# A change to a kernel

A Trainium2 kernel in raw Bass. Each change is traced through the code before it is run; then its result is given, and at the end why.

## The inputs

From the reference program:

~~~python
kernel_name = 'mk_vit_tower_d1_tok_img1024_r4_6f4315'
~~~

The reference program's inputs, by name, type and shape:

~~~text
x: float32 [64, 3, 96, 96]
L0_tok_W: float32 [256, 768]
L0_tok_b: float32 [256]
L0_tok_cls_token: float32 [1, 1, 256]
L0_tok_pos_embedding: float32 [1, 37, 256]
L0_attn_Wq: float32 [256, 256]
L0_attn_Wk: float32 [256, 256]
L0_attn_Wv: float32 [256, 256]
L0_attn_Wo: float32 [256, 256]
L0_attn_bo: float32 [256]
L0_ffn_router_w: float32 [64, 256]
L0_ffn_w_gate: float32 [64, 256, 192]
L0_ffn_w_up: float32 [64, 256, 192]
L0_ffn_w_down: float32 [64, 192, 256]
L0_ffn_ws_gate_up: float32 [256, 384]
L0_ffn_ws_down: float32 [192, 256]
~~~

## The kernel

This version passes the check below. Parts that the changes do not touch are left out, as marked.

~~~python
from contextlib import ExitStack
import concourse.bass as bass
from concourse import mybir
F32 = mybir.dt.float32
BF16 = mybir.dt.bfloat16
U32 = mybir.dt.uint32
I32 = mybir.dt.int32
ALU = mybir.AluOpType
ACT = mybir.ActivationFunctionType
AX = mybir.AxisListType.X
P = 128
BANK = 512
IMAGES, CH, SIDE, PATCH = 64, 3, 96, 16
PS = SIDE // PATCH
NP = PS * PS
S = NP + 1
D = 256
KD = D // P
H, HD = 16, 16
GI = 3
R = GI * S
# ... lines 22 to 27 stand in the diff
E, TOPK, F, CAP = 64, 8, 192, 128
FC, FP = 2, F // 2
SLOTS = E * CAP
ROW = D + E
NEG = -1e30
EPS = 1e-5
PAIR_ROWS = 2 * GI * CH * PS
PT_C = 2 * GI * S
HALF = 2
XCH = CH * HALF
RING = 20
EW = 2 * KD * F + FC * D
class Group:
    def __init__(self, b, c):
        self.q = 2 * b + c
        self.u = c % 2
        self.pair = b + c // 2
        last = isinstance(self.q, int) and self.q == GROUPS - 1
        self.images = IMAGES - GI * (GROUPS - 1) if last else GI
        self.rows = self.images * S
def vit_kernel(nc, x, W, b, cls, pos, Wq, Wk, Wv, Wo, bo, router_w, w_gate, w_up, w_down, ws_gate_up, ws_down, out):
    ctx = ExitStack()
    with ctx:
        def sb(name, shape, dt=F32):
            return ctx.enter_context(nc.sbuf_tensor(name, shape, dt))
        def sem(name):
            return ctx.enter_context(nc.semaphore(name))
# ... lines 55 to 58 left out
        before = sb("before", [P, R], BF16)
        ones = sb("ones", [P, R], BF16)
        headmask = sb("headmask", [P, HC])
        third = sb("third", [P, PC, PH])
        tri = sb("tri", [P, GI, S])
        causal = sb("causal", [P, S])
# ... lines 65 to 77 left out
        rT = sb("rT", [P, KD, E])
        wsgu = sb("wsgu", [P, KD, 2 * F])
        wsd = sb("wsd", [FP, FC, D])
        xraw = sb("xraw", [PAIR_ROWS, PATCH * SIDE])
        xw = sb("xw", [PAIR_ROWS, PS, PATCH * PATCH])
        pT = sb("pT", [P, XCH, PT_C])
        h = [sb(f"h{u}", [P, D]) for u in range(2)]
        hb = [sb(f"hb{u}", [P, D]) for u in range(2)]
        st1 = sb("st1", [P, 6])
        mv1 = sb("mv1", [P, 2])
        ve1 = sb("ve1", [P, 1])
        rs1 = sb("rs1", [P, 1])
# ... lines 90 to 95 stand in the diff
        mx = sb("mx", [P, H])
        sx = sb("sx", [P, H, S])
        prob = sb("prob", [P, H * S])
        probT = sb("probT", [P, PC, R])
        ctxsum = sb("ctxsum", [P, PC * PH, VW])
        rden = sb("rden", [P, H])
        cx = sb("cx", [P, H, HD])
        cxT = sb("cxT", [P, KD, R])
        h2 = [sb(f"h2{u}", [P, D]) for u in range(2)]
        st2 = sb("st2", [P, 6])
        mv2 = sb("mv2", [P, 2])
        ve2 = sb("ve2", [P, 1])
# ... lines 108 to 116 left out
        earlier = [sb(f"earlier{u}", [P, E], BF16) for u in range(2)]
# ... lines 118 to 133 left out
        xrow = [t.rearrange(dims)[:, c * ROW:(c + 1) * ROW] for t, dims in
                ((wT[:, :, :], "p a b -> p (a b)"), (kz[:, :, :, :], "p a b c -> p (a b c)")) for c in range(4)]
# ... lines 136 to 140 left out
        ps = ctx.enter_context(nc.psum_tensor("ps", [P, 8, BANK], F32))
# ... lines 142 to 159 left out
        wT_copied = sem("wT_copied")
        patches_turned = sem("patches_turned")
        patches_copied = sem("patches_copied")
        embedded = sem("embedded")
        h_ready = sem("h_ready")
        hb_ready = sem("hb_ready")
        ln1_stats = sem("ln1_stats")
        ln1_mean = sem("ln1_mean")
        ln1_var = sem("ln1_var")
        ln1_rstd = sem("ln1_rstd")
        xn_ready = sem("xn_ready")
        xn_turned = sem("xn_turned")
# ... lines 172 to 185 stand in the diff
        sum_a = sem("sum_a")
        sum_b = sem("sum_b")
        sum_ready = sem("sum_ready")
        rden_ready = sem("rden_ready")
        cx_ready = sem("cx_ready")
        cx_turned = sem("cx_turned")
        cxT_ready = sem("cxT_ready")
        wo_done = sem("wo_done")
        h2_ready = sem("h2_ready")
        ln2_stats = sem("ln2_stats")
        ln2_mean = sem("ln2_mean")
        ln2_var = sem("ln2_var")
# ... lines 198 to 246 left out
        PAIRS = GROUPS // 2
        EPAIRS = E // 2
        def x_pair(pair, images):
            rows = images * CH * PS
# ... lines 251 to 266 left out
        def _(sp):
# ... lines 268 to 270 left out
            for i in range(GI):
                sp.dma_start(posb[S * i:S * i + S, :], pos[0, :, :]).then_inc(pos_landed, 16)
                sp.dma_start(posadd[S * i:S * i + 1, :], cls[0, :, :]).then_inc(pos_landed, 16)
                sp.dma_start(posadd[S * i + 1:S * i + S, :],
                             b.rearrange("(o d) -> o d", o=1).broadcast_to([NP, D])).then_inc(pos_landed, 16)
# ... lines 276 to 278 left out
            sp.dma_start(bo_sb[0:R, :], bo.rearrange("(o d) -> o d", o=1).broadcast_to([R, D])).then_inc(bo_landed, 16)
# ... lines 280 to 285 left out
            def load_x(pair, images=2 * GI):
                sp.wait_ge(x_sorted, pair)
                sp.dma_start(*x_pair(pair, images)).then_inc(x_landed, 16)
# ... lines 289 to 302 left out
            sp.dma_start(acc[1].rearrange("(a p) c -> p a c", p=FP),
                         zero[0:FP, 0:D].unsqueeze(1).broadcast_to([FP, (T + P) // FP, D])).then_inc(rows_cleared, 16)
# ... lines 305 to 319 left out
            for q in range(2 * PAIRS - 5, GROUPS):
# ... lines 321 to 342 left out
        def _(pool):
# ... lines 344 to 352 left out
            step(pool.memset(headmask[:, :], 1.0))
# ... lines 354 to 367 left out
            step(pool.affine_select(out=headmask[:, :], in_=headmask[:, :], compare_op=ALU.is_ge, fill=0.0, base=0,
                                    pattern=[[-HD, HC]], channel_multiplier=1))
            step(pool.affine_select(out=third[:, :, :], in_=third[:, :, :], compare_op=ALU.is_ge, fill=0.0, base=0,
                                    pattern=[[0, PC], [-S, PH]], channel_multiplier=1))
            step(pool.affine_select(out=tri[:, :, :], in_=tri[:, :, :], compare_op=ALU.is_ge, fill=NEG, base=0,
                                    pattern=[[-S, GI], [-1, S]], channel_multiplier=1))
            done()
            step(pool.affine_select(out=headmask[:, :], in_=headmask[:, :], compare_op=ALU.is_ge, fill=0.0,
                                    base=HD - 1, pattern=[[HD, HC]], channel_multiplier=-1))
            step(pool.affine_select(out=third[:, :, :], in_=third[:, :, :], compare_op=ALU.is_ge, fill=0.0,
                                    base=S - 1, pattern=[[0, PC], [S, PH]], channel_multiplier=-1))
# ... lines 379 to 382 left out
            def add_bo(g):
# ... lines 384 to 388 left out
                pool.tensor_tensor(hb[g.u][0:g.rows, :], h[g.u][0:g.rows, :], bo_sb[0:g.rows, :],
                                   ALU.add).then_inc(hb_ready, 1)
# ... lines 391 to 401 left out
            def turn(b, c):
                here = 2 * b + c
                known = isinstance(here, int)
                if not known or 0 <= here - 1 < GROUPS:
                    rstd(Group(b, c - 1), ve2, rs2, ln2_var, ln2_rstd)
                if not known or here + 1 < GROUPS:
# ... lines 408 to 410 left out
                if not known or 0 <= here - 2 < GROUPS:
                    if known and here == 2:
# ... lines 413 to 419 left out
            for i in range(GROUPS - 3, GROUPS + 2):
# ... lines 421 to 428 left out
            def add(c):
                pool.indirect_dma_start(
                    acc[c % 2], bass.IndirectOffsetOnAxis(ap=tok[c % 8][:, :].bitcast(U32), axis=0),
                    ysc[c % 4][:, :], None, compute_op=ALU.add,
                ).then_inc(added[c % 2], 16)
            def step_two(e, c):
                known = isinstance(e, int)
                u = (c - 1) % 2
                if not known or e >= 1:
                    pool.wait_ge(ysc_ready, e)
                if not known or e >= 3:
                    pool.wait_ge(added[u], 8 * (e - 1 - u))
                pool.wait_ge(tok_ready, e + 5 if not known else min(e + 5, E))
                if not known or e + 5 < E:
                    take_tok(e + 5, c + 5)
                if not known or e >= 1:
                    add(c - 1)
                if not known or e + 4 < E:
# ... lines 447 to 465 left out
        def _(act):
            def sort_x(pair, images):
                rows = images * CH * PS
# ... lines 469 to 471 left out
                nc.scalar.activation(xw[0:rows, :, :].rearrange("p w (i j) -> p w i j", i=PATCH),
                                     xraw[0:rows, :].rearrange("p (i w j) -> p w i j", i=PATCH, w=PS),
                                     ACT.Copy).then_inc(x_sorted, 1)
            sort_x(0, 2 * GI)
            for n in range(4):
                act.wait_ge(wT_turned, n + 1)
                if n < 3:
                    nc.scalar.activation(wT[:, 2 * n:2 * n + 2, :].rearrange("p a b -> p (a b)"),
                                         ps[:, n, 0:2 * D], ACT.Copy).then_inc(wT_copied, 1)
                else:
                    nc.scalar.activation(rT[:, :, :].rearrange("p a b -> p (a b)"), ps[:, n, 0:KD * E],
                                         ACT.Copy).then_inc(wT_copied, 1)
            def copy_patches(pair, n, images):
                half, w3 = n // 2, n % 2
                act.wait_ge(patches_turned, 4 * pair + n + 1)
                if not (isinstance(pair, int) and pair == 0):
                    act.wait_ge(embedded, 2 * pair)
                rows = images * CH * PS
                src = ps[:, 7, 0:3 * rows].rearrange("p (w b c r) -> p b c r w", w=3, b=images, c=CH)
                for c in range(CH):
                    dst = pT[:, c * HALF + half, :].rearrange("p (b s) -> p b s", s=S)[:, 0:images, 1:S].rearrange(
                        "p b (r w) -> p b r w", r=PS)
                    ins = nc.scalar.activation(dst[:, :, :, 3 * w3:3 * w3 + 3], src[:, :, c, :, :], ACT.Copy)
                ins.then_inc(patches_copied, 1)
            def copy_xnT(g):
                act.wait_ge(xn_turned, g.q + 1)
                if not (isinstance(g.q, int) and g.q == 0):
                    act.wait_ge(v_done, g.q)
                for k in range(KD):
                    src = ps[:, 1, k * R:k * R + g.rows].rearrange("p (i s) -> p i s", s=S)
                    ins = nc.scalar.activation(xnT[:, k, 0:g.images, :, :],
# ... lines 503 to 520 stand in the diff
                act.wait_ge(cx_turned, g.q + 1)
                if not (isinstance(g.q, int) and g.q == 0):
                    act.wait_ge(wo_done, g.q)
                nc.scalar.activation(cxT[:, :, 0:g.rows], ps[:, 1, 0:KD * R].rearrange("p (k r) -> p k r", k=KD)[:, :, 0:g.rows],
                                     ACT.Copy).then_inc(cxT_ready, 1)
            def copy_xn2T(g):
                act.wait_ge(xn2_turned, g.q + 1)
                if not (isinstance(g.q, int) and g.q == 0):
# ... lines 529 to 540 stand in the diff
                    act.wait_ge(pv_done, g.q)
                a = ps[:, 2, 0:3 * R].rearrange("p (k r) -> p k r", k=3)
                z = ps[:, 3, 0:3 * R].rearrange("p (k r) -> p k r", k=3)
                nc.scalar.activation(probT[0:R, 0:3, 0:g.rows], a[0:R, :, 0:g.rows], ACT.Copy)
                nc.scalar.activation(probT[0:R, 3:5, 0:g.rows], z[0:R, 0:2, 0:g.rows], ACT.Copy)
                nc.scalar.activation(probT[0:S, 5, 0:g.rows], z[0:S, 2, 0:g.rows], ACT.Copy).then_inc(probT_ready, 1)
            def route_exp(g):
                act.wait_ge(shifted_ready, g.q + 1)
                if not (isinstance(g.q, int) and g.q == 0):
                    act.wait_ge(em_ready, g.q)
                nc.scalar.activation(ex[0:g.rows, :], shifted[0:g.rows, :], ACT.Exp).then_inc(ex_ready, 1)
            def shared_tanh(g):
# ... lines 553 to 555 left out
                nc.scalar.activation(th[:, :, 0:g.rows], ps[0:FP, 0, 0:2 * R].rearrange("p (k r) -> p k r", k=2)[:, :, 0:g.rows],
                                     ACT.Tanh, scale=0.5).then_inc(tanh_ready, 1)
            def turn(b, c):
                here = 2 * b + c
                known = isinstance(here, int)
                front = not known or here + 1 < GROUPS
                mid = not known or 0 <= here < GROUPS
                back = not known or 0 <= here - 1 < GROUPS
                pair = b + (c + 1) // 2
                images = 2 * GI
                if isinstance(pair, int):
                    images = min(images, IMAGES - 2 * GI * pair)
                turning = c % 2 == 1 and images > 0 and front
                if turning:
# ... lines 570 to 589 stand in the diff
                    sort_x(pair + 1, 2 * GI if not known else min(2 * GI, IMAGES - 2 * GI * (pair + 1)))
            act.wait_ge(consts_made, CONSTS)
            act.wait_ge(masks_made, 4)
            for i in range(-1, 3):
                turn(0, i)
            with act.Fori(1, PAIRS - 2) as b:
                turn(b, 1)
                turn(b, 2)
            for i in range(GROUPS - 3, GROUPS + 1):
                turn(0, i)
            def copy_xT(e, u):
                act.wait_ge(row_turned, e + 1)
                if not isinstance(e, int) or e >= 2:
                    act.wait_ge(e_gu_done, e - 1)
                nc.scalar.activation(xT[u][:, :, :].rearrange("p k r -> p (k r)"), ps[:, 2 + u, 0:KD * P],
                                     ACT.Copy).then_inc(xT_ready, 1)
# ... lines 606 to 610 left out
            def copy_hT(e, u):
# ... lines 612 to 614 left out
                nc.scalar.activation(hT[u][:, :, :].rearrange("p k r -> p (k r)"), ps[0:FP, 4 + u, 0:FC * P],
                                     ACT.Copy).then_inc(hT_ready, 1)
# ... lines 617 to 630 left out
        def _(pe):
# ... lines 632 to 644 left out
            def turn_patches(pair, n, images):
                half, w3 = n // 2, n % 2
                rows = images * CH * PS
                if n == 0:
                    pe.wait_ge(x_sorted, pair + 1)
                    if not (isinstance(pair, int) and pair < 1):
                        pe.wait_ge(res_ready, 2 * pair - 2)
                else:
                    pe.wait_ge(patches_copied, 4 * pair + n)
                for w in range(3):
                    ins = nc.tensor.transpose(ps[:, 7, w * rows:(w + 1) * rows],
                                              xw[0:rows, 3 * w3 + w, half * P:(half + 1) * P], ident[0:rows, 0:rows])
                ins.then_inc(patches_turned, 1)
# ... lines 658 to 675 left out
            def turn_xn(g):
                pe.wait_ge(xn_ready, g.q + 1)
                if not (isinstance(g.q, int) and g.q < 2):
                    pe.wait_ge(xn2T_ready, g.q - 1)
                elif g.q == 1:
                    pe.wait_ge(xnT_ready, 1)
                turn_two(g, xn, xn_turned)
            def project_qk(g):
                if isinstance(g.q, int) and g.q == 0:
                    pe.wait_ge(qk_landed, 32)
                pe.wait_ge(xnT_ready, g.q + 1)
# ... lines 687 to 693 stand in the diff
                                               xnT[:, k, 0:g.images, 0, :], start=(k == 0), stop=(k == KD - 1))
                ins.then_inc(qk_done, 1)
            def project_v(g):
                if isinstance(g.q, int) and g.q == 0:
                    pe.wait_ge(v_landed, 16)
                if not (isinstance(g.q, int) and g.q == 0):
                    pe.wait_ge(probT_ready, g.q)
                for i in range(g.images):
                    for k in range(KD):
                        ins = nc.tensor.matmul(ps[0:R, 2 + i // 2, (i % 2) * D:(i % 2 + 1) * D],
                                               xnT[:, k, i, :, :].rearrange("p a s -> p (a s)"), wv[:, k, :],
                                               start=(k == 0), stop=(k == KD - 1))
                ins.then_inc(v_done, 1)
            def scores(g, c):
# ... lines 708 to 722 stand in the diff
                    ins = nc.tensor.transpose(ps[0:cols, 2 + c // 3, (c % 3) * R:(c % 3) * R + g.rows],
                                              prob[0:g.rows, c * PH * S:c * PH * S + cols], ident[0:g.rows, 0:g.rows])
# ... lines 725 to 731 stand in the diff
                    ins = nc.tensor.matmul(
                        ps[0:g.rows, 5 + c // 3, 0:GI * 3 * wide].rearrange("p (i c w) -> p i c w", i=GI, c=3)[
                            :, 0:g.images, c % 3, :],
                        probT[0:rows, c, 0:g.rows],
                        vz[0:rows, 0:g.images, c * PH:(c + 1) * PH, :].rearrange("p i h d -> p i (h d)"),
                        start=True, stop=True)
                ins.then_inc(pv_done, 1)
            def turn_cx(g):
                pe.wait_ge(cx_ready, g.q + 1)
                if isinstance(g.q, int) and g.q == GROUPS - 1:
                    pe.wait_ge(xnT_ready, GROUPS)
                else:
# ... lines 744 to 754 left out
                ins.then_inc(wo_done, 1)
            def turn_xn2(g):
                pe.wait_ge(xn2_ready, g.q + 1)
                pe.wait_ge(cxT_ready, g.q + 1)
                turn_two(g, xs[g.u], xn2_turned)
            def route(g):
                pe.wait_ge(xn2T_ready, g.q + 1)
                pe.wait_ge(h2_ready, g.q + 1)
                for k in range(KD):
                    ins = nc.tensor.matmul(ps[0:g.rows, 4, 0:E], xn2T[:, k, 0:g.rows], rT[:, k, :],
                                           start=(k == 0), stop=(k == KD - 1))
                ins.then_inc(router_done, 1)
# ... lines 767 to 777 stand in the diff
                                               xn2T[:, k, 0:g.rows], start=(k == 0), stop=(k == KD - 1))
                ins.then_inc(gu_done, 1)
            def shared_down(g):
                pe.wait_ge(hs_ready, g.q + 1)
                pe.wait_ge(h_ready, min(g.q + 3, GROUPS) if isinstance(g.q, int) else g.q + 3)
                for j in range(FC):
                    ins = nc.tensor.matmul(ps[0:g.rows, 7, 0:D], hs[:, j, 0:g.rows], wsd[:, j, :],
                                           start=(j == 0), stop=(j == FC - 1))
                ins.then_inc(down_done, 1)
            def places(g):
                pe.wait_ge(chosen_ready, g.q + 1)
                pe.wait_ge(earlier_ready, g.q + 1)
# ... lines 790 to 794 left out
            def turn(b, c):
                here = 2 * b + c
                known = isinstance(here, int)
                front = not known or here + 1 < GROUPS
                mid = not known or 0 <= here < GROUPS
                back = not known or 0 <= here - 1 < GROUPS
                pair = b + (c + 1) // 2
                images = 2 * GI
                if isinstance(pair, int):
                    images = min(images, IMAGES - 2 * GI * pair)
                turning = c % 2 == 1 and images > 0 and front
                if turning:
# ... lines 807 to 844 stand in the diff
                turn(b, 1)
                turn(b, 2)
            for i in range(GROUPS - 3, GROUPS + 1):
                turn(0, i)
            pe.wait_ge(res_ready, GROUPS)
            pe.wait_ge(room_ready, GROUPS)
            def turn_rows(e, c, lap):
                pe.wait_ge(row_landed[c], 16 * (lap + 1))
                if not isinstance(e, int) or e >= 2:
                    pe.wait_ge(xT_ready, e - 1)
                for k in range(KD):
                    ins = nc.tensor.transpose(ps[:, 2 + c % 2, k * P:(k + 1) * P], xrow[c][:, k:D:KD], ident[:, :])
# ... lines 857 to 900 left out
        def _(dve):
# ... lines 902 to 908 left out
            for i in range(GI):
                V.tensor_copy(vz[:, i, :, HD], third[0:R, :, :].rearrange("p c r -> p (c r)")).then_inc(masks_made, 1)
            V.tensor_scalar(causal[:, :], tri[:, 0, :], third[:, 0, 0:1], None, ALU.mult).then_inc(dve_const, 1)
            for i in range(1, GI):
                dve.wait_ge(dve_const, i)
                V.scalar_tensor_tensor(out=causal[:, :], in0=tri[:, i, :], scalar=third[:, 0, i:i + 1],
                                       in1=causal[:, :], op0=ALU.mult, op1=ALU.add).then_inc(dve_const, 1)
            dve.wait_ge(pos_landed, 16 * 3 * GI)
            V.tensor_tensor(posb[0:R, :], posb[0:R, :], posadd[0:R, :], ALU.add).then_inc(masks_made, 1)
# ... lines 918 to 923 left out
            def norm(g, src, st, mv, ve, stats, mean, var):
# ... lines 925 to 929 left out
                V.tensor_scalar(ve[0:g.rows, :], mv[0:g.rows, 1:2], EPS, None, ALU.add).then_inc(var, 1)
            def tokens(g):
# ... lines 932 to 935 left out
                V.tensor_tensor(h[g.u][0:r, :], ps[0:r, 7, 0:D], posb[0:r, :], ALU.add).then_inc(h_ready, 1)
                dve.wait_ge(h_ready, g.q + 1)
                norm(g, h[g.u][0:r, :], st1, mv1, ve1, ln1_stats, ln1_mean, ln1_var)
            def normed(g):
# ... lines 940 to 942 left out
                    dve.wait_ge(xn_turned, g.q)
                V.tensor_scalar(xn[0:r, :], h[g.u][0:r, :], mv1[0:r, 0:1], rs1[0:r, 0:1], ALU.subtract,
                                ALU.mult).then_inc(xn_ready, 1)
            def copy_v(g):
                n = g.images
                dve.wait_ge(v_done, g.q + 1)
                if not (isinstance(g.q, int) and g.q == 0):
                    dve.wait_ge(pv_done, g.q)
                src = ps[0:R, 2:4, :].rearrange("p a b -> p (a b)")[:, 0:n * D].rearrange("p (i h d) -> p i h d", i=n, h=H)
                for i in range(n):
                    ins = V.tensor_tensor(vz[:, i, 0:H, 0:HD], src[:, i],
# ... lines 954 to 974 stand in the diff
                wide = PH * VW
                o = ps[0:r, 5:7, 0:3 * GI * wide].rearrange("p a (i w) -> p a i w", i=GI)
                s4 = ctxsum[0:r, :, :].rearrange("p (a w) d -> p a (w d)", a=2)
                V.tensor_scalar(s4, o[:, :, 0, :], third[0:r, 0, 0:1], None, ALU.mult).then_inc(sum_a, 1)
                for i in range(1, g.images):
                    dve.wait_ge((sum_a, sum_b)[i - 1], g.q + 1)
                    V.scalar_tensor_tensor(out=s4, in0=o[:, :, i, :], scalar=third[0:r, 0, i:i + 1], in1=s4,
                                           op0=ALU.mult, op1=ALU.add).then_inc((sum_b, sum_ready)[i - 1], 1)
                if g.images == 1:
                    dve.wait_ge(sum_a, g.q + 1)
                    V.tensor_copy(rden[0:r, 0:1], ctxsum[0:r, 0:1, 0]).then_inc(sum_ready, 1)
                dve.wait_ge(sum_ready, g.q + 1)
                V.reciprocal(rden[0:r, :], ctxsum[0:r, 0:H, HD]).then_inc(rden_ready, 1)
                dve.wait_ge(rden_ready, g.q + 1)
                if not (isinstance(g.q, int) and g.q == 0):
                    dve.wait_ge(cx_turned, g.q)
                V.tensor_tensor(cx[0:r, :, :], ctxsum[0:r, 0:H, 0:HD], rden[0:r, :].unsqueeze(2).broadcast_to([r, H, HD]),
                                ALU.mult).then_inc(cx_ready, 1)
            def residual(g):
                r = g.rows
                dve.wait_ge(wo_done, g.q + 1)
                dve.wait_ge(hb_ready, g.q + 1)
# ... lines 997 to 1002 stand in the diff
                if not (isinstance(g.q, int) and g.q < 2):
                    dve.wait_ge(row_stored[g.u], 16 * g.pair)
                dve.wait_ge(ln2_rstd, g.q + 1)
                V.tensor_scalar(xs[g.u][0:r, 0:D], h2[g.u][0:r, :], mv2[0:r, 0:1], rs2[0:r, 0:1], ALU.subtract,
                                ALU.mult).then_inc(xn2_ready, 1)
            def choose(g):
                r = g.rows
                dve.wait_ge(router_done, g.q + 1)
                V.tensor_copy(lg[0:r, :], ps[0:r, 4, 0:E]).then_inc(logits_ready, 1)
                constant_wait()
                dve.wait_ge(logits_ready, g.q + 1)
# ... lines 1014 to 1019 left out
                V.tensor_scalar(shifted[0:r, :], lg[0:r, :], top[0:r, 0:1], None, ALU.subtract).then_inc(shifted_ready, 1)
# ... lines 1021 to 1023 left out
                if not (isinstance(g.q, int) and g.q == GROUPS - 1):
                    if not (isinstance(g.q, int) and g.q == 0):
                        dve.wait_ge(places_done, g.q)
                    V.tensor_tensor(earlier[1 - g.u][0:R, :], earlier[g.u][0:R, :], chosen[g.u][0:R, :],
                                    ALU.add).then_inc(earlier_ready, 1)
            def weigh(g):
                r = g.rows
                dve.wait_ge(ex_ready, g.q + 1)
                V.tensor_tensor_reduce(em[0:r, :], ex[0:r, :], chosen[g.u][0:r, :], 1.0, 0.0, ALU.mult, ALU.add,
# ... lines 1033 to 1036 left out
                V.tensor_scalar(xs[g.u][0:r, D:D + E], em[0:r, :], wrec[0:r, 0:1], None, ALU.mult).then_inc(row_ready, 1)
            def place(g):
                r = g.rows
                dve.wait_ge(places_done, g.q + 1)
                V.scalar_tensor_tensor(out=room[0:r, :], in0=ps[0:r, 4, 0:E], scalar=float(-E), in1=base[0:r, :],
                                       op0=ALU.mult, op1=ALU.add)
                V.scalar_tensor_tensor(out=fits[0:r, :], in0=ps[0:r, 4, 0:E], scalar=float(CAP),
                                       in1=chosen[g.u][0:r, :], op0=ALU.is_lt, op1=ALU.mult).then_inc(room_ready, 1)
                dve.wait_ge(room_ready, g.q + 1)
                V.tensor_tensor(code[0:r, :], room[0:r, :], fits[0:r, :], ALU.mult).then_inc(code_ready, 1)
                constant_wait()
                dve.wait_ge(code_ready, g.q + 1)
                V.max(top2[0:r, :], code[0:r, :]).then_inc(top2_ready, 1)
                dve.wait_ge(top2_ready, g.q + 1)
                V.tensor_scalar(idx[g.u][0:r, :], top2[0:r, :], -1.0, float(SLOTS), ALU.mult, ALU.add).then_inc(idx_ready, 1)
            def shared_gate(g):
# ... lines 1053 to 1055 left out
                V.scalar_tensor_tensor(out=g1[:, :, 0:r], in0=th[:, :, 0:r], scalar=1.0, in1=gu[:, 0:2, 0:r],
                                       op0=ALU.add, op1=ALU.mult).then_inc(g1_ready, 1)
# ... lines 1058 to 1060 left out
                V.scalar_tensor_tensor(out=hs[:, :, 0:r], in0=g1[:, :, 0:r], scalar=0.5, in1=gu[:, 2:4, 0:r],
                                       op0=ALU.mult, op1=ALU.mult).then_inc(hs_ready, 1)
            def shared_add(g):
                r = g.rows
                dve.wait_ge(down_done, g.q + 1)
                if not (isinstance(g.q, int) and g.q < 2):
                    dve.wait_ge(res_stored[g.u], 16 * g.pair)
                V.tensor_tensor(res[g.u][0:r, :], ps[0:r, 7, 0:D], h2[g.u][0:r, :], ALU.add).then_inc(res_ready, 1)
            def turn(b, c):
                here = 2 * b + c
                known = isinstance(here, int)
                front = not known or here + 1 < GROUPS
# ... lines 1073 to 1083 stand in the diff
                    choose(Group(b, c - 1))
                if front:
                    normed(Group(b, c + 1))
# ... lines 1087 to 1102 stand in the diff
                if not isinstance(e, int) or e >= 2:
                    dve.wait_ge(hh_turned, e - 1)
                V.tensor_tensor(hh[u][:, :], sg[u][:, :], ps[:, u, F:2 * F], ALU.mult).then_inc(hh_ready, 1)
            def weighed(e, u, c):
                dve.wait_ge(e_down_done, e + 1)
                if not isinstance(e, int) or e >= 4:
                    dve.wait_ge(added[u], 8 * (e - u) - 16)
                V.tensor_scalar(ysc[c % 4][:, :], ps[:, 6 + u, 0:D], xrow[c][:, bass.ds(D + e, 1)], None,
                                ALU.mult).then_inc(ysc_ready, 1)
            def experts(m, first=False):
                for c in range(8):
                    e = 8 * m + c
# ... lines 1115 to 1121 left out
            for n in range(len(OUT_PARTS)):
                dve.wait_ge(sums_landed[n], 32)
                V.tensor_tensor(out_tile(0, n), out_tile(0, n), out_tile(1, n), ALU.add).then_inc(out_ready, 1)
# ... lines 1125 to 1127 left out
_OUTS = [((IMAGES, S, D), 'float32')]
# ... lines 1129 to 1146 left out
~~~

## The check

Each version is built for the chip and then run in the instruction-level simulator with its race detector on. The run must end, and the outputs must be finite and agree with the reference within bounds. A version can fail by a data race, a semaphore race, a deadlock, NaN or inf, wrong values, a read of memory that it has not written, or a refusal by the build. The simulator fills memory that was never written with NaN and refuses most reads of bytes that still belong to an earlier tile.

## Change 1, to the kernel above

~~~diff
--- before.py
+++ after.py
@@ -22,6 +22,7 @@
 GROUPS = -(-IMAGES // GI)
 T = IMAGES * S
 HC = H // KD
+HA = 4
 PH = 3
 PC = -(-H // PH)
 VW = HD + 1
@@ -90,6 +91,7 @@
         xn = sb("xn", [P, D])
         xnT = sb("xnT", [P, KD, GI, PH, S])
         qz = sb("qz", [P, KD, GI, R])
+        keys = sb("keys", [P, KD, R])
         kz = sb("kz", [P, KD, HC, R])
         vz = sb("vz", [R, GI, PC * PH, VW])
         sm = sb("sm", [P, H, S])
@@ -172,14 +174,16 @@
         xnT_ready = sem("xnT_ready")
         qk_done = sem("qk_done")
         q_ready = sem("q_ready")
+        keys_ready = sem("keys_ready")
         k_ready = sem("k_ready")
+        k_more_ready = sem("k_more_ready")
         v_done = sem("v_done")
         v_ready = sem("v_ready")
-        scores_done = sem("scores_done")
-        masked = sem("masked")
-        max_ready = sem("max_ready")
-        lowered = sem("lowered")
-        prob_ready = sem("prob_ready")
+        scores_done = [sem(f"scores_done{c}") for c in range(KD)]
+        masked = [sem(f"masked{c}") for c in range(KD)]
+        max_ready = [sem(f"max_ready{c}") for c in range(KD)]
+        lowered = [sem(f"lowered{c}") for c in range(KD)]
+        prob_ready = [sem(f"prob_ready{c}") for c in range(KD)]
         prob_turned = sem("prob_turned")
         probT_ready = sem("probT_ready")
         pv_done = sem("pv_done")
@@ -503,18 +507,18 @@
                                                src.unsqueeze(2).broadcast_to([P, g.images, PH, S]), ACT.Copy)
                 ins.then_inc(xnT_ready, 1)
             def copy_q(g):
-                act.wait_ge(qk_done, g.q + 1)
-                if not (isinstance(g.q, int) and g.q == 0):
-                    act.wait_ge(scores_done, g.q)
-                qk = ps[:, 0, 0:4 * R].rearrange("p (k r) -> p k r", k=4)
+                act.wait_ge(keys_ready, g.q + 1)
+                if not (isinstance(g.q, int) and g.q == 0):
+                    act.wait_ge(scores_done[1], g.q)
+                q = ps[:, 0, 0:KD * R].rearrange("p (k r) -> p k r", k=KD)
                 for c in range(KD):
                     zero_diag = qz[:, c, :, :].rearrange("p i r -> p (i r)")
                     dst = bass.AP(tensor=zero_diag.tensor, offset=zero_diag.offset,
                                   ap=[zero_diag.ap[0], [R + S, g.images], [1, S]])
-                    ins = nc.scalar.activation(dst, qk[:, c, 0:g.rows].rearrange("p (i s) -> p i s", i=g.images), ACT.Copy)
+                    ins = nc.scalar.activation(dst, q[:, c, 0:g.rows].rearrange("p (i s) -> p i s", i=g.images), ACT.Copy)
                 ins.then_inc(q_ready, 1)
-                for hd in range(HC):
-                    ins = nc.scalar.activation(kz[:, :, hd, 0:g.rows], qk[:, KD:2 * KD, 0:g.rows], ACT.Copy,
+                for hd in range(HA):
+                    ins = nc.scalar.activation(kz[:, :, hd, 0:g.rows], keys[:, :, 0:g.rows], ACT.Copy,
                                                scale=headmask[:, hd:hd + 1])
                 ins.then_inc(k_ready, 1)
             def copy_cxT(g):
@@ -529,12 +533,13 @@
                     act.wait_ge(gu_done, g.q)
                 nc.scalar.activation(xn2T[:, :, 0:g.rows], ps[:, 1, 0:KD * R].rearrange("p (k r) -> p k r", k=KD)[:, :, 0:g.rows],
                                      ACT.Copy).then_inc(xn2T_ready, 1)
-            def exp_probs(g):
-                act.wait_ge(lowered, g.q + 1)
+            def exp_probs(g, c):
+                act.wait_ge(lowered[c], g.q + 1)
                 if not (isinstance(g.q, int) and g.q == 0):
                     act.wait_ge(prob_turned, g.q)
-                nc.scalar.activation(prob[0:g.rows, :], sx[0:g.rows, :, :].rearrange("p h s -> p (h s)"), ACT.Exp,
-                                     scale=float(HD) ** -0.5).then_inc(prob_ready, 1)
+                nc.scalar.activation(prob[0:g.rows, c * HC * S:(c + 1) * HC * S],
+                                     sx[0:g.rows, c * HC:(c + 1) * HC, :].rearrange("p h s -> p (h s)"), ACT.Exp,
+                                     scale=float(HD) ** -0.5).then_inc(prob_ready[c], 1)
             def copy_probT(g):
                 act.wait_ge(prob_turned, g.q + 1)
                 if not (isinstance(g.q, int) and g.q == 0):
@@ -570,20 +575,25 @@
                     copy_patches(pair, 0, images)
                 if mid:
                     copy_q(Group(b, c))
+                if turning:
+                    copy_patches(pair, 1, images)
                 if back:
                     copy_cxT(Group(b, c - 1))
                 if turning:
-                    for n in range(1, 4):
-                        copy_patches(pair, n, images)
+                    copy_patches(pair, 2, images)
+                if mid:
+                    exp_probs(Group(b, c), 0)
+                if turning:
+                    copy_patches(pair, 3, images)
+                if mid:
+                    exp_probs(Group(b, c), 1)
                 if back:
                     copy_xn2T(Group(b, c - 1))
                 if mid:
-                    exp_probs(Group(b, c))
+                    copy_probT(Group(b, c))
                 if back:
                     shared_tanh(Group(b, c - 1))
                     route_exp(Group(b, c - 1))
-                if mid:
-                    copy_probT(Group(b, c))
                 if front:
                     copy_xnT(Group(b, c + 1))
                 if c % 2 == 0 and (not known or 2 * pair + 2 < GROUPS):
@@ -687,7 +697,7 @@
                 if not (isinstance(g.q, int) and g.q < 2):
                     pe.wait_ge(hs_ready, g.q - 1)
                 elif g.q == 1:
-                    pe.wait_ge(k_ready, 1)
+                    pe.wait_ge(q_ready, 1)
                 for c in range(2 * KD):
                     for k in range(KD):
                         ins = nc.tensor.matmul(ps[:, 0, c * R:c * R + g.rows], wqk[:, k, c * P:(c + 1) * P],
@@ -708,15 +718,16 @@
                 if c == 0:
                     pe.wait_ge(q_ready, g.q + 1)
                     pe.wait_ge(k_ready, g.q + 1)
+                    pe.wait_ge(k_more_ready, g.q + 1)
                     if not (isinstance(g.q, int) and g.q == 0):
                         pe.wait_ge(sum_ready, g.q)
                 for i in range(g.images):
                     ins = nc.tensor.matmul(ps[0:g.rows, 5 + c, 0:HC * S], qz[:, c, i, 0:g.rows],
                                            kz[:, c, :, S * i:S * i + S], start=(i == 0), stop=(i == g.images - 1))
-                if c == 1:
-                    ins.then_inc(scores_done, 1)
+                ins.then_inc(scores_done[c], 1)
             def turn_probs(g):
-                pe.wait_ge(prob_ready, g.q + 1)
+                for c in range(KD):
+                    pe.wait_ge(prob_ready[c], g.q + 1)
                 pe.wait_ge(v_ready, g.q + 1)
                 for c in range(PC):
                     cols = min(PH * S, H * S - c * PH * S)
@@ -725,7 +736,8 @@
                 ins.then_inc(prob_turned, 1)
             def context(g):
                 pe.wait_ge(probT_ready, g.q + 1)
-                pe.wait_ge(masked, g.q + 1)
+                for c in range(KD):
+                    pe.wait_ge(masked[c], g.q + 1)
                 for c in range(PC):
                     rows = min(PH * S, H * S - c * PH * S)
                     wide = PH * VW
@@ -767,11 +779,8 @@
             def shared_up(g):
                 if isinstance(g.q, int) and g.q == 0:
                     pe.wait_ge(shared_landed, 32)
-                if isinstance(g.q, int) and g.q == GROUPS - 1:
-                    pe.wait_ge(k_ready, GROUPS)
-                else:
-                    pe.wait_ge(k_ready, g.q + 2)
-                    pe.wait_ge(q_ready, g.q + 2)
+                behind = GROUPS if isinstance(g.q, int) and g.q == GROUPS - 1 else g.q + 2
+                pe.wait_ge(q_ready, behind)
                 for j in range(2 * FC):
                     for k in range(KD):
                         ins = nc.tensor.matmul(ps[0:FP, 0, j * R:j * R + g.rows], wsgu[:, k, j * FP:(j + 1) * FP],
@@ -807,38 +816,38 @@
                     turn_patches(pair, 0, images)
                 if mid:
                     project_qk(Group(b, c))
+                if turning:
+                    turn_patches(pair, 1, images)
+                if mid:
+                    project_v(Group(b, c))
                 if back:
                     turn_cx(Group(b, c - 1))
                 if turning:
-                    turn_patches(pair, 1, images)
-                if mid:
-                    project_v(Group(b, c))
-                if turning:
                     turn_patches(pair, 2, images)
+                if mid:
+                    scores(Group(b, c), 0)
                 if back:
                     project_o(Group(b, c - 1))
-                if mid:
-                    scores(Group(b, c), 0)
                 if turning:
                     turn_patches(pair, 3, images)
                 if mid:
                     scores(Group(b, c), 1)
-                if back:
-                    turn_xn2(Group(b, c - 1))
                 if front:
                     embed(Group(b, c + 1))
                 if back:
+                    turn_xn2(Group(b, c - 1))
+                if mid:
+                    turn_probs(Group(b, c))
+                if back:
                     route(Group(b, c - 1))
                     shared_up(Group(b, c - 1))
                 if mid:
-                    turn_probs(Group(b, c))
+                    context(Group(b, c))
                 if front:
                     turn_xn(Group(b, c + 1))
                 if back:
                     shared_down(Group(b, c - 1))
                     places(Group(b, c - 1))
-                if mid:
-                    context(Group(b, c))
             for i in range(-1, 3):
                 turn(0, i)
             with pe.Fori(1, PAIRS - 2) as b:
@@ -954,21 +963,31 @@
                                           third[0:R, :, :].rearrange("p c r -> p (c r)")[:, 0:H].unsqueeze(2).broadcast_to([R, H, HD]),
                                           ALU.mult)
                 ins.then_inc(v_ready, 1)
-            def softmax(g):
+            def more_keys(g):
+                dve.wait_ge(qk_done, g.q + 1)
+                if not (isinstance(g.q, int) and g.q == 0):
+                    dve.wait_ge(k_ready, g.q)
+                k = ps[:, 0, KD * R:2 * KD * R].rearrange("p (k r) -> p k r", k=KD)
+                V.tensor_copy(keys[:, :, 0:g.rows], k[:, :, 0:g.rows]).then_inc(keys_ready, 1)
+                dve.wait_ge(keys_ready, g.q + 1)
+                if not (isinstance(g.q, int) and g.q == 0):
+                    dve.wait_ge(scores_done[1], g.q)
+                for hd in range(HA, HC):
+                    ins = V.tensor_scalar(kz[:, :, hd, 0:g.rows], keys[:, :, 0:g.rows], headmask[:, hd:hd + 1], None, ALU.mult)
+                ins.then_inc(k_more_ready, 1)
+            def softmax(g, c):
                 r = g.rows
-                dve.wait_ge(scores_done, g.q + 1)
-                for c in range(KD):
-                    ins = V.tensor_tensor(sm[0:r, c * HC:(c + 1) * HC, :],
-                                          ps[0:r, 5 + c, 0:HC * S].rearrange("p (h s) -> p h s", h=HC),
-                                          causal[0:r, :].unsqueeze(1).broadcast_to([r, HC, S]), ALU.add)
-                ins.then_inc(masked, 1)
-                dve.wait_ge(masked, g.q + 1)
-                V.tensor_reduce(mx[0:r, :], sm[0:r, :, :], AX, ALU.max).then_inc(max_ready, 1)
-                dve.wait_ge(max_ready, g.q + 1)
-                if not (isinstance(g.q, int) and g.q == 0):
-                    dve.wait_ge(prob_ready, g.q)
-                V.tensor_tensor(sx[0:r, :, :], sm[0:r, :, :], mx[0:r, :].unsqueeze(2).broadcast_to([r, H, S]),
-                                ALU.subtract).then_inc(lowered, 1)
+                hs_c = slice(c * HC, (c + 1) * HC)
+                dve.wait_ge(scores_done[c], g.q + 1)
+                V.tensor_tensor(sm[0:r, hs_c, :], ps[0:r, 5 + c, 0:HC * S].rearrange("p (h s) -> p h s", h=HC),
+                                causal[0:r, :].unsqueeze(1).broadcast_to([r, HC, S]), ALU.add).then_inc(masked[c], 1)
+                dve.wait_ge(masked[c], g.q + 1)
+                V.tensor_reduce(mx[0:r, hs_c], sm[0:r, hs_c, :], AX, ALU.max).then_inc(max_ready[c], 1)
+                dve.wait_ge(max_ready[c], g.q + 1)
+                if not (isinstance(g.q, int) and g.q == 0):
+                    dve.wait_ge(prob_ready[c], g.q)
+                V.tensor_tensor(sx[0:r, hs_c, :], sm[0:r, hs_c, :], mx[0:r, hs_c].unsqueeze(2).broadcast_to([r, HC, S]),
+                                ALU.subtract).then_inc(lowered[c], 1)
             def gather_context(g):
                 r = g.rows
                 dve.wait_ge(pv_done, g.q + 1)
@@ -997,6 +1016,8 @@
                 V.tensor_tensor(h2[g.u][0:r, :], ps[0:r, 4, 0:D], hb[g.u][0:r, :], ALU.add).then_inc(h2_ready, 1)
                 dve.wait_ge(h2_ready, g.q + 1)
                 norm(g, h2[g.u][0:r, :], st2, mv2, ve2, ln2_stats, ln2_mean, ln2_var)
+            def normed_two(g):
+                r = g.rows
                 if not (isinstance(g.q, int) and g.q < 2):
                     dve.wait_ge(scattered[g.u], 16 * TOPK * g.pair)
                 V.tensor_scalar(number[g.u][:, :], number[g.u][:, :], 2.0 * R, None, ALU.add).then_inc(number_ready, 1)
@@ -1073,11 +1094,18 @@
                 mid = not known or 0 <= here < GROUPS
                 back = not known or 0 <= here - 1 < GROUPS
                 if mid:
+                    more_keys(Group(b, c))
+                if not known or 0 <= here - 2 < GROUPS:
+                    place(Group(b, c - 2))
+                if mid:
                     copy_v(Group(b, c))
+                    softmax(Group(b, c), 0)
                 if back:
                     residual(Group(b, c - 1))
                 if mid:
-                    softmax(Group(b, c))
+                    softmax(Group(b, c), 1)
+                if back:
+                    normed_two(Group(b, c - 1))
                 if front:
                     tokens(Group(b, c + 1))
                 if back:
@@ -1087,16 +1115,16 @@
                 if back:
                     shared_gate(Group(b, c - 1))
                     weigh(Group(b, c - 1))
+                if mid:
+                    gather_context(Group(b, c))
+                if back:
                     shared_add(Group(b, c - 1))
-                    place(Group(b, c - 1))
-                if mid:
-                    gather_context(Group(b, c))
             for i in range(-1, 3):
                 turn(0, i)
             with dve.Fori(1, PAIRS - 2) as b:
                 turn(b, 1)
                 turn(b, 2)
-            for i in range(GROUPS - 3, GROUPS + 1):
+            for i in range(GROUPS - 3, GROUPS + 2):
                 turn(0, i)
             def hidden(e, u):
                 dve.wait_ge(silu_ready, e + 1)
~~~

### Trace

1. Hunks in order.
- `HA = 4`; new SBUF `keys` [P, 2, 111] fp32 (888 bytes a partition, small).
- New semaphores `keys_ready`, `k_more_ready`; `scores_done`, `masked`, `max_ready`, `lowered`, `prob_ready` become pairs.
- ACT `copy_q`: waits `keys_ready`, `scores_done[1]`; Q from bank 0; `kz` heads 0-3 from `keys`.
- ACT `exp_probs(g, c)`: half of `prob` per call.
- ACT `turn` reordered.
- PE `project_qk`, `shared_up`: wait on `q_ready` in place of `k_ready` (bank 0).
- PE `scores`, `turn_probs`, `context`: per-half waits and increments (banks 5, 6, 2, 3).
- PE `turn` reordered (banks 0-7).
- DVE `more_keys` new (bank 0, `keys`, `kz` heads 4-7); `softmax` per half.
- DVE `residual` split, `normed_two` new.
- DVE `turn` reordered; `place` moves to group `c - 2`; the tail runs to `GROUPS + 2`.

Numbers: S = 37, R = 111, GROUPS = 22, HC = 8, PAIRS = 11.

2. Bank 0 readers. `more_keys(q)` waits `qk_done >= q+1` and reads columns 222-443; ACT reads columns 0-221 only after `keys_ready >= q+1`, so two engines never share the bank. `q_ready` follows both reads. `shared_up(g)` waits `q_ready >= g+2`, `project_qk(1)` waits `q_ready >= 1`, later groups wait `hs_ready >= q-1`. For q = 21, `behind = 22`, the final count. Bank 0 is ordered.

3. `keys` and `kz`. The write of `keys(q)` waits `k_ready >= q`, ACT's reads of group q-1. DVE's own reads of group q-1 raise `k_more_ready`, which `scores(q-1, 0)` waits on, and `softmax(q-1, 0)` waited `scores_done[0] >= q` earlier on DVE. Both writers of `kz` wait `scores_done[1] >= q`; heads 0-3 and 4-7 are disjoint and cover HC = 8. `scores(q, 0)` waits both `k_ready` and `k_more_ready`. `headmask[:, hd:hd+1]` is an fp32 pointer scalar in SBUF, legal on DVE. DVE's wait on the Pool constants is in left-out lines; the printed prologue already reads `third` and `tri` from the same Pool block.

4. Split softmax. `scores_done[0]` fires after the bank 5 matmuls; DVE reads bank 5 while PE writes bank 6, a different bank. `sx` half c is rewritten after `prob_ready[c] >= q`. `sm` and `mx` half c: the last reader raises `lowered[c]`, which leads through `exp_probs`, `turn_probs(q-1)` and PE program order to `scores_done[c] >= q+1`. The Trainium skill, page "PSUM — Partial Sum Buffer", states that matmuls start and complete in program order. `prob` columns are 0-295 and 296-591, together H·S = 592. `context` waits both `masked`; `scores(q,0)` still waits `sum_ready >= q`, covering bank 6 as well.

5. Bank 1 in turn q, PE order: `turn_cx(q-1)`, `turn_xn2(q-1)`, `turn_xn(q+1)`. `turn_xn2` waits `cxT_ready`, `turn_xn(q+1)` waits `xn2T_ready >= q`. The general wait of `turn_cx` is left out; the printed last-group branch uses `xnT_ready`, and `project_qk(q)`, earlier on PE, waits `xnT_ready >= q+1` in any case.

6. Bank 7. `turn_patches` n > 0 waits `patches_copied`; n = 0 waits `res_ready >= 2*pair-2`. In odd turn q = 2p-1 the last writer is `shared_down(2p-3)`, read by `shared_add(2p-3)` in DVE turn q-1, count 2p-2. It matches. `shared_down(g)` waits `h_ready >= g+3`. The waits of `embed` are left out; its position between patches and `shared_down` is unchanged.

7. Banks 2, 3. `project_v(q)` waits `probT_ready >= q`; `turn_probs(q)` waits `v_ready >= q+1`. No overlap.

8. Bank 4 now has a moved reader. Sequence in PE turn q: `project_o(q-1)` writes (read by `residual` as `ps[0:r, 4, 0:D]`), `route(q-1)` writes after `h2_ready`, `places(q-1)` writes after `chosen_ready`. `place(q-1)` used to run in DVE turn q and now runs in turn q+1. Does `project_o(q)`, in PE turn q+1, wait for it? The `project_o` waits are left out. The printed lines give a chain: `place(q-1)` precedes `copy_v(q+1)` and `softmax(q+1, 0)` on DVE, but `project_o(q)` precedes `scores(q+1, 1)` and follows `scores(q+1, 0)`, which waits `k_more_ready >= q+2`, raised by `more_keys(q+1)`, issued before `place(q-1)`. So that chain does not cover it. Before the change `turn_cx(q)` waited `cx_ready >= q+1` from `gather_context(q)`, issued right after `place(q-1)`, and `place` waits its own `room_ready` after the bank 4 reads, so the old order held without an explicit wait. In the new code `gather_context(q)` runs before `place(q-1)`. The ordering then rests on whether `project_o` holds a `room_ready` wait. `room_ready` is printed as a PE wait at `pe.wait_ge(room_ready, GROUPS)`; the left-out lines 744-754 decide the per-group case.

9. If such a wait stands, `room_ready >= q` for `project_o(q)`: `place(q-1)` needs `places_done >= q` (PE turn q, done) and `more_keys(q+1)` needs `qk_done >= q+2` (PE turn q+1, before `project_o`). It is satisfiable, with no cycle.

10. Deadlock walk of turn q. PE `turn_cx(q-1)` needs `gather_context(q-1)`, DVE turn q-1. `scores(q,0)` needs ACT `copy_q(q)` and `more_keys(q)`, both early. ACT `copy_cxT(q-1)` follows `turn_cx`; `copy_patches 2` follows `turn_patches 2`; `exp_probs(q,0)` needs `softmax(q,0)`, behind `copy_v(q)`, available. `turn_patches 3` needs copy 2 only. `exp_probs(q,1)` needs `softmax(q,1)`, behind `residual(q-1)`, which needs `project_o(q-1)`, needing `cxT_ready`: ACT did that earlier. `turn_xn2(q-1)` needs `normed_two(q-1)`, which needs `ln2_rstd` from Pool turn q. `tokens(q+1)` follows `embed`. `choose(q-1)` needs `route`, after `turn_probs(q)`, after both exps. `shared_gate(q-1)` needs `shared_tanh`, behind `copy_probT(q)`, available. `gather_context(q)` needs `context(q)`; `turn_xn(q+1)` needs `normed(q+1)`, already issued. `shared_add` follows `shared_down`. No printed cycle.

11. Pool against the later `place`. Pool turn h holds `rstd(h-1)`, the front work for h+1, then work for group h-2 (scatter, needing `idx`). `place(h-2)` now runs at the start of DVE turn h and needs nothing from Pool turn h. `normed_two(h-1)` waits the scatter of h-3, Pool turn h-1, needing `place(h-3)`, DVE turn h-1. Satisfiable. The `number[u]` increment for h-1 and the `idx[u]` write for h-2 have different parity; `idx` of h-4 was scattered before `normed_two(h-2)` passed, in turn h-1. `chosen[u]` of h-2 is read by `place` in turn h and rewritten by `choose(h)` in turn h+1, after the `code_ready` wait.

12. Counts of `place`: prologue turns 2 gives group 0; loop b = 1..8 gives turns 3..18, groups 1..16; tail turns 19..23 give 17..21. All 22 groups, and turn 23 has front, mid and back false.

13. Weighing. No printed fault is certain. The riskiest access is the bank 4 read in `place(q-1)` against `project_o(q)`: the printed lines no longer order it and the deciding waits are left out. Many other bank reuses in the printed code carry an explicit wait even where an earlier wait on PE implied it, as with `h2_ready` in `route`, and `room_ready` rides on the last bank 4 read for PE's use. The forecast is a pass, with a bank 4 race as the main alternative.

Verdict before the run: it passes the check (chance of passing: 66 in 100).

### Result

The version passed the check.

## Why change 1 passed

A near version failed with a data race:

~~~text
PsumBankConflict: PSUM bank conflict (core 0): Activation READ(ps) and the earlier DVE READ(ps) both use PSUM bank 0, partitions 0-31, and nothing orders them: the earlier instruction is DVE instruction #19 and engine Activation is only synchronized with DVE instructions through #16.
[cut]
~~~

From that version to this one (the hunks that bear on the fault; 3 others are left out):

~~~diff
--- before.py
+++ after.py
@@ -92,4 +92,5 @@
         xnT = sb("xnT", [P, KD, GI, PH, S])
         qz = sb("qz", [P, KD, GI, R])
+        keys = sb("keys", [P, KD, R])
         kz = sb("kz", [P, KD, HC, R])
         vz = sb("vz", [R, GI, PC * PH, VW])
@@ -174,4 +175,5 @@
         qk_done = sem("qk_done")
         q_ready = sem("q_ready")
+        keys_ready = sem("keys_ready")
         k_ready = sem("k_ready")
         k_more_ready = sem("k_more_ready")
@@ -506,16 +508,16 @@
                 ins.then_inc(xnT_ready, 1)
             def copy_q(g):
-                act.wait_ge(qk_done, g.q + 1)
+                act.wait_ge(keys_ready, g.q + 1)
                 if not (isinstance(g.q, int) and g.q == 0):
                     act.wait_ge(scores_done[1], g.q)
-                qk = ps[:, 0, 0:4 * R].rearrange("p (k r) -> p k r", k=4)
+                q = ps[:, 0, 0:KD * R].rearrange("p (k r) -> p k r", k=KD)
                 for c in range(KD):
                     zero_diag = qz[:, c, :, :].rearrange("p i r -> p (i r)")
                     dst = bass.AP(tensor=zero_diag.tensor, offset=zero_diag.offset,
                                   ap=[zero_diag.ap[0], [R + S, g.images], [1, S]])
-                    ins = nc.scalar.activation(dst, qk[:, c, 0:g.rows].rearrange("p (i s) -> p i s", i=g.images), ACT.Copy)
+                    ins = nc.scalar.activation(dst, q[:, c, 0:g.rows].rearrange("p (i s) -> p i s", i=g.images), ACT.Copy)
                 ins.then_inc(q_ready, 1)
                 for hd in range(HA):
-                    ins = nc.scalar.activation(kz[:, :, hd, 0:g.rows], qk[:, KD:2 * KD, 0:g.rows], ACT.Copy,
+                    ins = nc.scalar.activation(kz[:, :, hd, 0:g.rows], keys[:, :, 0:g.rows], ACT.Copy,
                                                scale=headmask[:, hd:hd + 1])
                 ins.then_inc(k_ready, 1)
@@ -967,8 +967,12 @@
                 dve.wait_ge(qk_done, g.q + 1)
                 if not (isinstance(g.q, int) and g.q == 0):
+                    dve.wait_ge(k_ready, g.q)
+                k = ps[:, 0, KD * R:2 * KD * R].rearrange("p (k r) -> p k r", k=KD)
+                V.tensor_copy(keys[:, :, 0:g.rows], k[:, :, 0:g.rows]).then_inc(keys_ready, 1)
+                dve.wait_ge(keys_ready, g.q + 1)
+                if not (isinstance(g.q, int) and g.q == 0):
                     dve.wait_ge(scores_done[1], g.q)
-                k = ps[:, 0, KD * R:2 * KD * R].rearrange("p (k r) -> p k r", k=KD)
                 for hd in range(HA, HC):
-                    ins = V.tensor_scalar(kz[:, :, hd, 0:g.rows], k[:, :, 0:g.rows], headmask[:, hd:hd + 1], None, ALU.mult)
+                    ins = V.tensor_scalar(kz[:, :, hd, 0:g.rows], keys[:, :, 0:g.rows], headmask[:, hd:hd + 1], None, ALU.mult)
                 ins.then_inc(k_more_ready, 1)
             def softmax(g, c):
~~~

The most exposed place is PSUM bank 0 after `project_qk`, which now has two readers: DVE takes the keys (columns 222-443) and ACT takes the queries (columns 0-221).

The deciding rule is in the Trainium skill, page "PSUM — Partial Sum Buffer": two engines on one bank × quadrant collide, read against read included, even at disjoint columns. The message applies the same rule.

The order comes from `V.tensor_copy(keys[:, :, 0:g.rows], k[:, :, 0:g.rows]).then_inc(keys_ready, 1)` and `act.wait_ge(keys_ready, g.q + 1)` in `copy_q`. That copy is the only DVE read of bank 0 in `more_keys`, and it completes before ACT reads `q`. Both `kz` writers then read `keys` in SBUF, and `dve.wait_ge(k_ready, g.q)` guards its rewrite.

In the near version both `copy_q` and `more_keys` waited on `qk_done` and read bank 0 directly, with no wait of one on the other. That fits "Activation READ(ps) and the earlier DVE READ(ps)" on bank 0. DVE instruction #19 is likely one of the `tensor_scalar` reads of `k`, and the ACT read is likely in `copy_q`. Before the change those ACT reads were safe because `copy_q` alone read the projection. The pass is a simulator result; the chip was not run.

The trace in hindsight. The forecast was right. Step 2 decided it: ACT reads bank 0 only after `keys_ready >= q+1`, the order the near version lacked.

Steps 8, 9 and 13 rested on the left-out waits of `project_o`. The `room_ready` wait there was a guess, argued from the style of other waits. Steps 3, 6 and 11 leaned on left-out lines for the constants wait, `embed` and the Pool scatter.

The pass shows that the race detector found no conflict between `place(q-1)` and `project_o(q)` on bank 4, and that no deadlock occurred. It does not show which line orders that pair. Step 13 ranked bank 4 as riskiest, while the near version broke on bank 0.

To carry over. When work on one matmul result is split between ScalarE and VectorE, check that their reads of the same PSUM bank × quadrant are ordered by a semaphore between the two readers. A common wait on the producer and disjoint columns do not order them.
